# A change to a kernel

A Trainium2 kernel in raw Bass. Each change is traced through the code before it is run; then its result is given, and at the end why.

## The inputs

From the reference program:

~~~python
kernel_name = 'mk_macaron_d2_jaxref_r8_6f1f97'
~~~

The reference program's inputs, by name, type and shape:

~~~text
L0_attn_x: float32 [2, 512, 256]
L0_attn_w_qkv: float32 [256, 768]
L0_attn_w_out: float32 [256, 256]
L0_attn_ln_scale: float32 [16]
L0_attn_ln_bias: float32 [16]
L0_ffn_weight: float32 [256, 256]
L0_ffn_lora_A: float32 [8, 16, 256]
L0_ffn_lora_B: float32 [8, 256, 16]
L0_ffn_router_w: float32 [8, 256]
L1_attn_Wq: float32 [256, 256]
L1_attn_Wk: float32 [256, 256]
L1_attn_Wv: float32 [256, 256]
L1_attn_Wo: float32 [256, 256]
L1_attn_lambda_q1: float32 [8]
L1_attn_lambda_k1: float32 [8]
L1_attn_lambda_q2: float32 [8]
L1_attn_lambda_k2: float32 [8]
L1_attn_subln_weight: float32 [16]
L1_ffn_gate_w: float32 [32, 256]
L1_ffn_w1: float32 [32, 256, 176]
L1_ffn_w2: float32 [32, 176, 256]
L1_ffn_w3: float32 [32, 256, 176]
L1_ffn_sw1: float32 [256, 352]
L1_ffn_sw2: float32 [352, 256]
L1_ffn_sw3: float32 [256, 352]
~~~

## The kernel

This version passes the check below. Parts that the changes do not touch are left out, as marked.

~~~python
from contextlib import ExitStack
import concourse.bass as bass
from concourse import mybir
F32 = mybir.dt.float32
BF16 = mybir.dt.bfloat16
U32 = mybir.dt.uint32
ALU = mybir.AluOpType
ACT = mybir.ActivationFunctionType
AX_X = mybir.AxisListType.X
P = 128
B, N, D = 2, 512, 256
T = B * N // P
TB = N // P
C = D // P
# ... lines 15 to 19 left out
HD = 16
MU = 4
# ... lines 22 to 25 left out
NE, TOPK, CAP, INTER = 32, 6, 256, 176
IH = INTER // 2
IC = 64
IA = INTER - IC
EPAD = NE + 2
SI = 2 * INTER
ROW = D + 1 + NE
SLOTS = NE * CAP
NB = 4
# ... lines 35 to 42 left out
def macaron_kernel(nc, d, out):
    ctx = ExitStack()
    with ctx:
# ... lines 46 to 49 left out
        parts = [nc.dram_tensor(f"parts{n}", [2, B, D // w, KPARTS, w, N], BF16, kind="Internal").ap()
                 for n, w in enumerate((HD, HD // 2))]
# ... lines 52 to 55 left out
        XT = sb("XT", [P, C, B * N])
        V = sb("V", [P, T, D])
        W13 = sb("W13", [P, NE * C * 2 * INTER])
        WF = sb("WF", [P, C, FW - LE + LW])
        LB = sb("LB", [P, D])
        WA = sb("WA", [P, C, 4 * D])
        SW13 = V[:, :, :].rearrange("p t d -> p (t d)")[:, 0:C * 2 * SI].rearrange("p (c n) -> p c n", c=C)
        SW2 = sb("SW2", [P, 3, D])
        GW = sb("GW", [P, C, NE])
        stack_mem = sb("stack_mem", [P, 8192])
        e_mem = sb("e_mem", [P, 4096])
# ... lines 67 to 94 left out
        lgt = sb("lgt", [P, 2, P])
        s4 = sb("s4", [P, 4])
        hs1 = sb("hs1", [P, 2, 32])
        hs2 = sb("hs2", [P, 2, 32])
        hs3 = sb("hs3", [P, 2, 32])
        hs4 = sb("hs4", [P, 2, 32])
        rec = sb("rec", [P, 2, TB, MU])
        amap = sb("amap", [P, TB, MU, HD])
        nm = sb("nm", [P, 2, TB, MU])
        nmr = sb("nmr", [P, TB, MU])
        one = sb("one", [P, 1])
        turn = sb("turn", [P, 1])
        mp = sb("mp", [P, TB, 3, MU], BF16)
        mr = sb("mr", [3 * MU, N], BF16)
        m8 = sb("m8", [P, T])
        rs8 = sb("rs8", [P, T])
        pe_ = sb("pe", [P, T, EPAD])
        rep8 = sb("rep8", [P, T, 8])
        mkb = sb("mkb", [P, T, NE], BF16)
        s8 = sb("s8", [P, T, 8])
        s8z = sb("s8z", [P, T, 8])
        idx = sb("idx", [P, T, 8], U32)
        meta_w = sb("meta_w", [P, NB, 2])
        meta_i = sb("meta_i", [P, NB, 2], U32)
        PS = ctx.enter_context(nc.psum_tensor("PS", [P, 8, 512], F32))
        KS = [stack_mem[:, 2048 * r:2048 * r + 1024].bitcast(BF16).rearrange("p (m t) -> p m t", m=MU) for r in range(4)]
        QS = [stack_mem[:, 2048 * r + 1024:2048 * r + 2048].bitcast(BF16).rearrange("p (m t) -> p m t", m=MU) for r in range(4)]
        E = [e_mem[:, 2048 * r:2048 * r + 2048].rearrange("p (m t) -> p m t", m=MU) for r in range(2)]
# ... lines 123 to 130 stand in the diff
            x, h = r % 2, r // 2 % 2
            return slice(2 * x + h, 2 * x + h + 1)
        FULL = [e_mem[:, 3072 + 512 * r:3584 + 512 * r] for r in range(2)]
        EJ = [mem.rearrange("p (m t) -> p m t", m=MU) for mem in
              (stack_mem[:, 0:2048], stack_mem[:, 2048:4096], e_mem[:, 0:2048], e_mem[:, 2048:4096])]
        RT1 = [e_mem[:, 512 * r:512 * r + 512] for r in range(2)]
        RT2 = [e_mem[:, 1024 + 512 * r:1536 + 512 * r] for r in range(2)]
        ZS = [e_mem[:, 512 * g:512 * g + 512] for g in range(2)]
        ZF = [e_mem[:, 1024 + 512 * g:1536 + 512 * g] for g in range(2)]
        at = [0]
        def take(mem, n):
            at[0] += n
            return mem[:, at[0] - n:at[0]]
        ROUTE = (NE - NB) * C * 2 * INTER
        at[0] = ROUTE
        SRC = take(W13, T * ROW).rearrange("p (t r) -> p t r", t=T)
        rpe = take(W13, TB * EPAD).rearrange("p (t e) -> p t e", t=TB)
        mk = take(W13, TB * NE).rearrange("p (t e) -> p t e", t=TB)
        wt = take(W13, TB * NE).rearrange("p (t e) -> p t e", t=TB)
        at[0] = 0
        XB = [take(stack_mem, 2 * ROW).rearrange("p (s r) -> p s r", s=2) for _ in range(NB)]
        W2E = [take(stack_mem, 512).rearrange("p (i n) -> p i n", i=2) for _ in range(NB)]
        XBT = [take(stack_mem, 512).rearrange("p (c s) -> p c s", c=C) for _ in range(2)]
        OB = [take(stack_mem, 512).rearrange("p (s n) -> p s n", s=2) for _ in range(NB)]
        at[0] = 0
        HSH = [take(e_mem, SI) for _ in range(2)]
        GSH = [take(e_mem, SI) for _ in range(2)]
# ... lines 158 to 164 stand in the diff
        WFF = WF[:, :, :].rearrange("p c n -> p (c n)")
        rms = take(WFF, 4 * P).rearrange("p (k h) -> p k h", k=4)
        HSQ = [take(WFF, P).rearrange("p (t d) -> p t d", t=TB) for _ in range(2)]
        AHEAD = 28
        UNITS = 16
        SIDE_ROW = dict(xt0=200, xt1=204, out0=212, out1=216, ln0=236, ln1=240, route=256)
        def row_bank(z):
            return 3 + (z + sum(at_row <= z for at_row in SIDE_ROW.values())) % 3
        def side_bank(name):
            z = SIDE_ROW[name]
            return 3 + (z + sum(at_row < z for at_row in SIDE_ROW.values())) % 3
        FLOG = [PS[:, 2 * h + 1, P:2 * P].rearrange("p (t e) -> p t e", t=TB) for h in range(2)]
        LOG = [[PS[:, bank, P:2 * P].rearrange("p (t e) -> p t e", t=TB) for bank in banks] for banks in ((4, 6), (side_bank("route"), 6))]
        POS = [[PS[:, bank, o:o + TB * NE].rearrange("p (t e) -> p t e", t=TB) for bank, o in where]
               for where in (((5, 0), (7, 0)), ((side_bank("route"), 2 * P), (7, 0)))]
        LOGITS = ((4, 6), (side_bank("route"), 6))
        MT = PS[0:3 * MU, 7, 0:N // 2].bitcast(BF16)
        STORED = 16 * (3 + KPARTS)
        STACK = 16 * 2 * len(RUNS)
        names = """ident_in x_in0 x_in1 x_in2 x_in3 ffw_in attn0_in attn1_in shared_in sw13_in w13_in const_in lam_in
        pool_const init_rows dve_self pool_self final_store
        ln_var0 ln_rstd0 xn_ready0 xt_psum0 xt_ready0 ln_var1 ln_rstd1 xn_ready1 xt_psum1 xt_ready1
        ff_pad ff_log ff_lcopy ff_lt ff_shift ff_exp ff_a ff_acopy ff_g ff_gt ff_z ff_out ff_done
        a0_proj a0_v a0_rope a0_sum a0_mean a0_center a0_square a0_var a0_rstd a0_norm a0_full
        sp_psum sp_high sp_rest sp_mid sp_parts sp_stored00 sp_stored01 sp_stored10 sp_stored11
        u0_scores u0_square u0_far u0_masked u0_e u0_av u0_os u0_ot u0_rec u0_rows u0_va
        att_ready0 att_ready1 wo_psum0 wo_psum1 res_done0 res_done1
        a1_v_psum a1_v stack_pad01 stack_pad23 lam_sum lam_exp rms_var rms_rstd u1_sq u1_sum w13_tail
# ... lines 193 to 198 left out
        e_h e_silu e_g e_out e_ob pool_turn y_added0 y_added1 y_sum""".split()
        S = {n: sem(n) for n in names}
        stk = [sem(f"stack_in{r}") for r in range(4)]
        block = ctx.enter_context(nc.Block())
        def bc(ap, shape, dim):
            return ap.unsqueeze(dim).broadcast_to(shape)
        LN_TURN = [0, 1, 3, 4, 5, 7]
        @block.sync
        def _(sp):
            for q in range(4):
                sp.dma_start(X[:, 2 * q:2 * q + 2, :], d["x"][2 * P * q:2 * P * (q + 1), :]
                             .rearrange("(t p) d -> p t d", p=P)).then_inc(S[f"x_in{q}"], 16)
            sp.dma_start(ident[:, :], d["ident"]).then_inc(S["ident_in"], 16)
            sp.dma_start(WF[:, :, 0:FW], d["wf"]).then_inc(S["ffw_in"], 16)
            sp.dma_start(LB[:, :], d["lb"]).then_inc(S["ffw_in"], 16)
            for dst, src in ((mask, "mask"), (trif, "trif"), (slot0, "slot0"), (tok, "tok")):
                sp.dma_start(dst[:, :], d[src]).then_inc(S["const_in"], 16)
            for dst, src in ((rope_c, "rope_c"), (rope_s, "rope_s"), (empty, "empty")):
                sp.dma_start(dst[:, :, :], d[src]).then_inc(S["const_in"], 16)
            sp.dma_start(WA[:, :, :], d["wa0"]).then_inc(S["attn0_in"], 16)
            for j, name in enumerate(("ln_scale", "ln_bias")):
                sp.dma_start(lnsb[:, j:j + 1], bc(d[name], [P // HD, HD], 0)).then_inc(S["attn0_in"], 16)
            sp.dma_start(SW2[:, :, :], d["sw2"]).then_inc(S["shared_in"], 16)
            sp.dma_start(GW[:, :, :], d["gw"]).then_inc(S["shared_in"], 16)
            for j, name in enumerate(("lq1", "lk1", "lq2", "lk2")):
                sp.dma_start(lamv[:, j, :], bc(d[name], [P, 8], 0)).then_inc(S["lam_in"], 16)
            sp.dma_start(subw[:, :], bc(d["subln"], [P // HD, HD], 0)).then_inc(S["lam_in"], 16)
            slots = xbuf.rearrange("(e s p) r -> p e s r", s=2, p=P)
            sp.wait_ge(S["const_in"], 16 * 7)
            for s in range(2):
                sp.dma_start(slots[:, :, s, :], bc(empty[:, s, :], [P, NE, ROW], 1)).then_inc(S["init_rows"], 16)
# ... lines 230 to 235 stand in the diff
                    for dst, x, c in ((QS, 0, cq), (KS, 1, ck)):
                        src = parts[n][x, b, bass.ds(g * MU, MU), c:c + count, :, :]
                        sp.dma_start(dst[slot][w * first:w * (first + count), :, :],
                                     src.rearrange("m c i t -> (c i) m t")).then_inc(stk[slot], 16)
            def store_part(n, b, h, c):
                w = parts[n].shape[4]
                maps = slice(h * (P // w), (h + 1) * (P // w))
                for x in range(2):
                    ready = T + 4 * b + 2 * h + x + 1 if n else TB * (b + 1)
                    sp.wait_ge(S[("sp_high", "sp_mid", "sp_parts")[c]], ready)
                    for slot in range(c, KPARTS if x else 3, 3):
                        sp.dma_start(parts[n][x, b, maps, slot, :, :], PT[b][c][:, 2 * x + h, :])\
                            .then_inc(S[f"sp_stored{b}{h}"], 16)
            def parts_stored(n, b, h):
                sp.wait_ge(S[f"sp_stored{b}{h}"], STORED * (n + 1))
            def experts(n):
                def load(e, k, first=False):
                    if not (first and n == 0):
                        sp.wait_ge(S["e_meta"], n * NE + e - NB + 1)
                        sp.wait_ge(S["e_xbt_psum"], n * NE + e - NB + 1)
                        sp.wait_ge(S["e_out"], n * NE + e - NB + 1)
                    sp.dma_start(XB[k], xbuf[bass.ds(e * CAP, CAP), :].rearrange("(s p) r -> p s r", p=P))\
                        .then_inc(S[f"e_xb{k}"], 16)
                    sp.dma_start(W2E[k][0:IH, 0, :], d["w2"][bass.ds(e * IH, IH), 0:D]).then_inc(S[f"e_w2{k}"], 16)
                    sp.dma_start(W2E[k][IH:IA, 0, :], d["w2"][bass.ds(e * IH, IA - IH), D:]).then_inc(S[f"e_w2{k}"], 16)
                    for s in range(2):
                        sp.dma_start(W2E[k][s * IC:(s + 1) * IC, 1, :], d["w2"][bass.ds(e * IH + (IA - IH), IC), D:])\
                            .then_inc(S[f"e_w2{k}"], 16)
                for r in range(2):
# ... lines 265 to 271 stand in the diff
            def store_tiles(n):
                for t in range(T):
                    sp.wait_ge(S["s_y"], n * T + t + 1)
                    sp.dma_start(y_dram[n][0][t * P:(t + 1) * P, :], X[:, t, :]).then_inc(S["y_stored"], 16)
            def load_sum(n):
                for k, dst in enumerate((X, XN)):
                    sp.wait_ge(S[f"y_added{k}"], 16 * NE * (n + 1))
                    for q in range(4):
                        sp.dma_start(dst[:, 2 * q:2 * q + 2, :], y_dram[n][k][2 * P * q:2 * P * (q + 1), :]
                                     .rearrange("(t p) d -> p t d", p=P)).then_inc(S[f"x_in{q}"], 16)
            def store_half(n, b, h):
                for c in range(3):
                    store_part(n, b, h, c)
            def load_unit0(u):
                b, g = u // 4, u % 4
                if g % 2 == 0:
                    parts_stored(0, b, g // 2)
                if u >= 2:
                    sp.wait_ge(S["u0_scores"], 8 * u - 8)
                load_stack(0, 2 + u % 2, g, b)
            store_half(0, 0, 0)
            load_unit0(0)
            load_unit0(1)
            store_half(0, 0, 1)
            store_half(0, 1, 0)
            load_unit0(2)
# ... lines 298 to 308 stand in the diff
            sp.dma_start(WA[:, :, :], d["wa1"]).then_inc(S["attn1_in"], 16)
            store_tiles(0)
            experts(0)
            load_sum(0)
            for s in range(2):
                sp.dma_start(slots[:, :, s, D:], bc(empty[:, s, D:], [P, NE, ROW - D], 1)).then_inc(S["init_rows"], 16)
            def max_rows(u, slot):
                sp.wait_ge(S["u1_mr"], u + 1)
                sp.dma_start(QS[slot][96:99, :, :], mr[:, :]).then_inc(S["u1_mrow"], 16)
            def load_unit(u):
                load_stack(1, u % 4, u % 8, u // 8)
            store_half(1, 0, 0)
            parts_stored(1, 0, 0)
            load_unit(0)
            store_half(1, 0, 1)
            load_unit(1)
            load_unit(2)
            max_rows(0, 0)
            store_half(1, 1, 0)
            load_unit(3)
            max_rows(1, 1)
            store_half(1, 1, 1)
            for b in range(B):
                for h in range(2):
                    if b + h:
                        parts_stored(1, b, h)
            for u in range(UNITS - 4):
                sp.wait_ge(S["u1_scores"], 16 * u + 16)
# ... lines 337 to 344 stand in the diff
            sp.dma_start(SW13, d["sw13"]).then_inc(S["sw13_in"], 16)
            store_tiles(1)
            experts(1)
            load_sum(1)
            rows = out.rearrange("b n d -> (b n) d")
            for q in range(4):
                sp.wait_ge(S["y_sum"], 4 + q + 1)
                sp.dma_start(rows[2 * P * q:2 * P * (q + 1), :].rearrange("(t p) d -> p t d", p=P), X[:, 2 * q:2 * q + 2, :])\
                    .then_inc(S["final_store"], 16)
            sp.wait_ge(S["final_store"], 64)
        @block.tensor
        def _(pe):
            mm = nc.tensor.matmul
            def transpose_pair(turn, b, i, ready, value, bank=None):
                pe.wait_ge(ready, value)
                q = 2 * b + i
                for c in range(C):
                    for h in range(2):
                        o = c * 256 + h * P
                        last = nc.tensor.transpose(PS[:, q if bank is None else bank, o:o + P],
                                                   XN[:, 2 * q + h, c * P:(c + 1) * P], ident[:, :])
                last.then_inc(S[f"xt_psum{b}"], 1)
            def ln_pair(n, b, i, bank=None):
                transpose_pair(LN_TURN[n], b, i, S[f"xn_ready{b}"], TB * n + 2 * i + 2, bank)
            def ln_transposes(n, b):
                for i in range(2):
                    ln_pair(n, b, i)
            def xt_wait(turn, b, i):
# ... lines 373 to 375 left out
            def tile_logits(bank, b, weights):
                for c in range(C):
                    for i in range(TB):
                        last = mm(PS[32 * i:32 * i + 32, bank, 0:P], weights[:, c, :], xt(c, TB * b + i),
                                  start=(c == 0), stop=(c == C - 1), skip_group_check=True)
# ... lines 381 to 387 left out
            def ff_lora(n, b):
                for c in range(C):
                    last = mm(PS[:, 2 * b, :], WF[:, c, D:D + LE * RANK], XT[:, c, b * N:(b + 1) * N],
                              start=(c == 0), stop=(c == C - 1))
# ... lines 392 to 398 left out
            def ff_base(b):
                for i in range(TB):
                    for c in range(C):
                        mm(PS[:, 4 + 2 * b + i // 2, (i % 2) * D:(i % 2 + 1) * D], xt(c, TB * b + i), WF[:, c, 0:D],
                           start=(i % 2 == 0 and c == 0), stop=False, skip_group_check=True)
            def ff_add(n, b):
                pe.wait_ge(S["ff_z"], 2 * n + b + 1)
                for i in range(TB):
                    last = mm(PS[:, 4 + 2 * b + i // 2, (i % 2) * D:(i % 2 + 1) * D], ZS[b][:, i * P:(i + 1) * P], LB[:, :],
                              start=False, stop=True, skip_group_check=True)
# ... lines 409 to 430 left out
            def out_tile(k, b, i, h, bank=None):
                xt_wait(2 + 4 * k, b, i)
                for c in range(C):
                    last = mm(PS[:, 4 + 2 * b + i if bank is None else bank, h * D:(h + 1) * D], xt(c, TB * b + 2 * i + h), WA[:, c, 3 * D:],
                              start=(c == 0), stop=(c == C - 1))
# ... lines 436 to 479 left out
            def attn0():
# ... lines 481 to 483 left out
                for s in range(T + 3):
# ... lines 485 to 487 left out
                    if s < T:
# ... lines 489 to 492 left out
                        for o, lo, hi in ((4, 0, 2 * D), (5, 2 * D, 3 * D)):
                            for c in range(C):
                                last = mm(PS[:, o + 2 * (s % 2), 0:hi - lo], xt(c, s), WA[:, c, lo:hi],
                                          start=(c == 0), stop=(c == C - 1))
# ... lines 497 to 506 left out
                def scores(u, j, hp):
# ... lines 508 to 517 left out
                    for k in range(2):
                        m = 2 * hp + k
                        last = mm(PS[:, bank + k, 0:N - j * P], KS[slot][:, m, j * P:(j + 1) * P],
                                  QS[slot][:, m, j * P:N], start=True, stop=True)
                    last.then_inc(S["u0_scores"], 1)
                def av(u, j):
# ... lines 524 to 529 left out
                    for m in range(MU):
                        last = mm(PS[32 * m:32 * m + 32, 6, j * P:N], VA[:, u % 2, j, m, :],
                                  EJ[j][:, m, 0:N - j * P], start=(j == 0), stop=(j == TB - 1),
                                  skip_group_check=True)
# ... lines 534 to 569 left out
            def positions(n, h):
                pe.wait_ge(S[f"g_mask{h}"], n + 1)
                for i in range(TB):
                    t = TB * h + i
                    for k in range(t + 1):
                        last = mm(POS[n][h][:, i, :], (ones if k < t else tri)[:, :], mkb[:, k, :],
                                  start=(k == 0), stop=(k == t))
                last.then_inc(S[f"g_pos{h}"], 1)
            def first_half(n, t):
                q = n * T + t
                for k in range(2):
                    if t >= 2:
                        pe.wait_ge(S["s_g"], q - 1)
                    for c in range(C):
                        last = mm(PS[:, 2 * k + t % 2, 0:SI], xt(c, t), SW13[:, c, k * SI:(k + 1) * SI],
                                  start=(c == 0), stop=(c == C - 1))
                last.then_inc(S["s_h"], 1)
            def shared(n):
                def second_half(t):
# ... lines 589 to 592 left out
                    for k in range(3):
                        w = min(P, SI - k * P)
                        last = nc.tensor.transpose(PS[0:w, 4, k * P:(k + 1) * P], GSH[t % 2][:, k * P:k * P + w], ident[:, :])
                    last.then_inc(S["s_gt_psum"], 1)
                    pe.wait_ge(S["s_gt"], q + 1)
                    if t >= 1:
                        pe.wait_ge(S["s_y"], q)
                    for k in range(3):
                        w = min(P, SI - k * P)
                        last = mm(PS[:, 5, 0:D], GTS[0:w, k, :], SW2[0:w, k, :], start=(k == 0), stop=(k == 2))
                    last.then_inc(S["s_out"], 1)
                if n == 0:
                    pe.wait_ge(S["sw13_in"], 16)
                    first_half(0, 0)
                    first_half(0, 1)
                    positions(0, 1)
                pe.wait_ge(S["g_weight0"], n + 1)
                for t in range(T):
                    second_half(t)
                    if t + 2 < T:
                        first_half(n, t + 2)
            def experts(n):
                def turn_x(e, k, h, fresh=False):
                    pe.wait_ge(S[f"e_xb{k}"], 16 * (NE // NB) * n + 16 * (h + 1))
                    if not fresh:
                        pe.wait_ge(S["e_xbt"], NE * n + e - 1)
                    for c in range(C):
                        for s in range(2):
                            last = nc.tensor.transpose(PS[:, k % 2, c * 256 + s * P:c * 256 + (s + 1) * P],
                                                       XB[k][:, s, c * P:(c + 1) * P], ident[:, :])
                    last.then_inc(S["e_xbt_psum"], 1)
# ... lines 624 to 646 stand in the diff
                    pe.wait_ge(S[f"e_w2{k}"], 64 * (NE // NB) * n + 64 * (h + 1))
                    if not fresh:
                        pe.wait_ge(S["e_ob"], NE * n + e)
                    for s in range(2):
                        mm(PS[:, 6 + s, 0:D], GEA[k % 2][0:IA, s * P:(s + 1) * P], W2E[k][0:IA, 0, :], start=True, stop=False)
                    for s in range(2):
                        rows = slice(s * IC, (s + 1) * IC)
                        last = mm(PS[:, 6 + s, 0:D], GEC[k % 2][rows, :], W2E[k][rows, 1, :], start=False, stop=True)
# ... lines 655 to 671 stand in the diff
                    for k in range(NB):
                        step(NB * h + k, k, h)
                for k in range(NB):
                    step(NE - NB + k, k, NE // NB - 1, last=True)
                down(NE - 1, NB - 1, NE // NB - 1, False)
            def attn1():
                ln_transposes(4, 0)
                pe.wait_ge(S["attn1_in"], 16)
                for r in range(8):
                    b, half, x = r // 4, r // 2 % 2, r % 2
                    if r == 4:
                        ln_transposes(4, 1)
                    xt_wait(LN_TURN[4], b, 1)
                    if r >= 2:
                        pe.wait_ge(S["sp_rest"], T + r - 1)
                    for c in range(C):
                        last = mm(PS[:, 6 + r % 2, :], WA[:, c, x * D + half * P:x * D + (half + 1) * P],
                                  XT[:, c, b * N:(b + 1) * N], start=(c == 0), stop=(c == C - 1))
                    last.then_inc(S["sp_psum"], 1)
                def project_v(t):
                    if t >= 2:
                        pe.wait_ge(S["a1_v"], t - 1)
                    for c in range(C):
                        last = mm(PS[:, t % 2, 0:D], xt(c, t), WA[:, c, 2 * D:3 * D], start=(c == 0), stop=(c == C - 1))
                    last.then_inc(S["a1_v_psum"], 1)
                def bank_free(bank, z, side=None):
                    for back in range(z - 1, max(z - 4, -1), -1):
                        for name, ready, value in (("xt0", "xt_ready0", 13), ("xt1", "xt_ready0", 14), ("out0", "res_done0", 3),
# ... lines 700 to 706 left out
                def row_scores(z):
# ... lines 708 to 712 left out
                    mm(PS[:, row_bank(z), :], QS[slot][0:96, x % MU, x // MU * P:(x // MU + 1) * P], KS[slot][0:96, x % MU, :],
# ... lines 714 to 722 left out
                def av(u, j):
                    pe.wait_ge(S["u1_exp"], 16 * u + 4 * j + 4)
                    for m in range(MU):
                        last = mm(PS[32 * m:32 * m + 32, 6, :], VA[:, u % 2, j, m // 2, :], E[j % 2][:, m, :],
                                  start=(j == 0), stop=(j == TB - 1), skip_group_check=True)
# ... lines 728 to 760 left out
                def unit(u):
                    pe.wait_ge(S["u1_mrow"], 16 * u + 16)
                    pe.wait_ge(S["u1_va"], u + 1)
                    for j in range(TB):
# ... lines 765 to 772 left out
                        for m in range(MU):
# ... lines 774 to 776 left out
                            mm(PS[:, y % 3, :], KS[u % 4][0:99, m, j * P:(j + 1) * P], QS[u % 4][0:99, m, :],
# ... lines 778 to 819 left out
        def _(dve):
# ... lines 821 to 826 left out
            def add_sums(n, q):
                dve.wait_ge(S[f"x_in{q}"], 16 * (3 + 2 * n))
                pair = slice(2 * q, 2 * q + 2)
                v.tensor_tensor(X[:, pair, :], X[:, pair, :], XN[:, pair, :], ALU.add).then_inc(S["y_sum"], 1)
            def moments(n, b):
                tiles = slice(TB * b, TB * b + TB)
# ... lines 833 to 1029 left out
            def shift(n, h):
                t4 = slice(TB * h, TB * h + TB)
# ... lines 1032 to 1034 left out
            def choose(n, h):
                t4 = slice(TB * h, TB * h + TB)
# ... lines 1037 to 1049 left out
            def place(n, h):
                t4 = slice(TB * h, TB * h + TB)
                dve.wait_ge(S[f"g_pos{h}"], n + 1)
                ch.link(v.scalar_tensor_tensor(mk[:, :, :], POS[n][h], float(CAP), mk[:, :, :], ALU.is_lt, ALU.mult))
# ... lines 1054 to 1066 left out
            def shared(n):
                def gate(t):
                    q = n * T + t
                    dve.wait_ge(S["s_silu"], q + 1)
                    if t >= 2:
                        dve.wait_ge(S["s_gt_psum"], q - 1)
                    v.tensor_tensor(GSH[t % 2], HSH[t % 2], PS[:, 2 + t % 2, 0:SI], ALU.mult).then_inc(S["s_g"], 1)
                def add(t):
                    dve.wait_ge(S["s_out"], n * T + t + 1)
                    v.scalar_tensor_tensor(X[:, t, :], PS[:, 5, 0:D], 0.5, X[:, t, :], ALU.mult, ALU.add)\
                        .then_inc(S["s_y"], 1)
                gate(0)
                gate(1)
                for t in range(T):
                    add(t)
                    if t + 2 < T:
                        gate(t + 2)
            def experts(n):
                def turned(e, k, fresh=False):
                    dve.wait_ge(S["e_xbt_psum"], NE * n + e + 1)
                    if not fresh:
                        dve.wait_ge(S["e_h"], 2 * (NE * n + e) - 2)
                    v.tensor_copy(XBT[k % 2], PS[:, k % 2, :].rearrange("p (c s) -> p c s", c=C)).then_inc(S["e_xbt"], 1)
                def step(e, k, h, first=False, last=False):
                    dve.wait_ge(S[f"e_xb{k}"], 16 * (NE // NB) * n + 16 * (h + 1))
                    if not first:
                        dve.wait_ge(S[f"y_added{k % 2}"], 32 * (NE // 2 * n + 2 * h + k // 2 - 1))
                        dve.wait_ge(S["e_ob"], NE * n + e - NB + 1)
                    v.tensor_scalar(meta_w[:, k, :], XB[k][:, :, bass.ds(D + 1 + e, 1)].rearrange("p s o -> p (s o)"),
                                    0.5, None, ALU.mult)
                    v.tensor_copy(meta_i[:, k, :], XB[k][:, :, D]).then_inc(S["e_meta"], 1)
                    if not (last and k == NB - 1):
# ... lines 1099 to 1108 stand in the diff
                with dve.Fori(1, NE // NB - 1) as h:
                    for k in range(NB):
                        step(NB * h + k, k, h)
                for k in range(NB):
                    step(NE - NB + k, k, NE // NB - 1, last=True)
            def attn1():
                for b in range(B):
                    for q in (2 * b, 2 * b + 1):
                        add_sums(0, q)
                        dve.wait_ge(S["y_sum"], q + 1)
                        last = stats(q)
                    ch.link(last)
                    moments(4, b)
                    norm(4, b)
                for r in range(8):
                    rest(T + r, r % 2, PS[:, 6 + r % 2:7 + r % 2, :], PT[r // 4][0][:, qk_part(r), :], 1)
                def maximum(z):
                    w, x = z // 16, z % 16
                    if x == 0 and w >= 2:
                        dve.wait_ge(S["u1_split"], w - 1)
                    dve.wait_ge(S["u1_max"], z + 1)
                    v.tensor_reduce(nm[:, w % 2, x // MU, x % MU:x % MU + 1], PS[:, row_bank(z), :],
                                    AX_X, ALU.max, negate=True).then_inc(S["u1_maxed"], 1)
                def head_rows(b, g):
                    return XN[:, TB * b:TB * b + TB, g * 32:(g + 1) * 32]
                def head_sums(b, g):
                    for k in range(2):
                        last = v.tensor_reduce(rms[:, k, :].rearrange("p (t h) -> p t h", t=T)[:, TB * b:TB * b + TB, 2 * g:2 * g + 2],
# ... lines 1137 to 1146 left out
                def inverse_rms(b):
                    h = slice(TB * 16 * b, TB * 16 * (b + 1))
# ... lines 1149 to 1152 left out
                def scale_rows(b):
                    h = slice(TB * 16 * b, TB * 16 * (b + 1))
# ... lines 1155 to 1158 left out
                    for q in (2 * b, 2 * b + 1):
                        h = slice(32 * q, 32 * q + 32)
# ... lines 1161 to 1235 left out
        def _(act):
            act_fn = nc.scalar.activation
            def evacuate_pair(turn, b, i, bank, scale=1.0):
                act.wait_ge(S[f"xt_psum{b}"], 2 * turn + i + 1)
                q = 2 * b + i
                act_fn(XT[:, :, q * 256:(q + 1) * 256], PS[:, bank, :].rearrange("p (c t) -> p c t", c=C), ACT.Copy,
# ... lines 1242 to 1245 left out
            def deviation(n, b):
                tiles = slice(TB * b, TB * b + TB)
                act.wait_ge(S[f"ln_var{b}"], n + 1)
                act_fn(rstd[:, tiles], rv[:, tiles], ACT.Sqrt).then_inc(S[f"ln_rstd{b}"], 1)
            def ff_copy_logits(n, b):
                act.wait_ge(S["ff_log"], 2 * n + b + 1)
                act_fn(lgt[:, b, :], PS[:, 2 * b + 1, 0:P], ACT.Copy).then_inc(S["ff_lcopy"], 1)
            def ff_exp(n, b):
                act.wait_ge(S["ff_shift"], 2 * n + b + 1)
                act_fn(ep[:, :, 0:LE], el[:, :, :], ACT.Exp).then_inc(S["ff_exp"], 1)
            def ff_copy_lora(n, b):
                act.wait_ge(S["ff_a"], 2 * n + b + 1)
                act_fn(ZF[b], PS[:, 2 * b, :], ACT.Copy).then_inc(S["ff_acopy"], 1)
# ... lines 1259 to 1274 left out
            def copy_logits(n, h):
                act.wait_ge(S[f"g_log{h}"], n + 1)
                act_fn(lgt[:, h, :], PS[:, LOGITS[n][h], 0:P], ACT.Copy).then_inc(S[f"g_lcopy{h}"], 1)
            def exp(n, h):
                probs = pe_[:, TB * h:TB * h + TB, 0:NE]
                act.wait_ge(S[f"g_shift{h}"], n + 1)
                act_fn(probs, probs, ACT.Exp).then_inc(S[f"g_exp{h}"], 1)
            def copy_rows(h):
                for t in range(TB * h, TB * h + TB):
                    act_fn(SRC[:, t, 0:D], XN[:, t, :], ACT.Copy).then_inc(S["g_copy"], 1)
            def post0():
# ... lines 1286 to 1306 left out
                act_fn(lam[:, 1:3], m4[:, 0:2], ACT.Exp).then_inc(S["lam_exp"], 1)
# ... lines 1308 to 1316 left out
            def split_high(q, dst, full):
                act_fn(dst, full, ACT.Copy).then_inc(S["sp_high"], 1)
            def split_mid(q, r, dst, n):
                act.wait_ge(S["sp_rest"], q + 1)
                act_fn(dst, R1[r].rearrange("p (x t) -> p x t", x=n), ACT.Copy).then_inc(S["sp_mid"], 1)
            def attn0():
                act.wait_ge(S["attn0_in"], 48)
                for s in range(T + 4):
                    if s < T:
                        act.wait_ge(S["a0_proj"], s + 1)
                        act_fn(V[:, s, :], PS[:, 5 + 2 * (s % 2), 0:D], ACT.Copy).then_inc(S["a0_v"], 1)
# ... lines 1328 to 1330 left out
                    if 0 <= t < T:
# ... lines 1332 to 1334 left out
                        act_fn(FULL[t % 2], PS[:, t % 2, :], ACT.Identity, bias=lnsb[:, 1:2], scale=lnsb[:, 0:1])\
# ... lines 1336 to 1340 left out
                    if 0 <= t < T:
# ... lines 1342 to 1344 left out
                        act_fn(SQ[t % 2], Y4[t % 4], ACT.Square).then_inc(S["a0_square"], 1)
                    t = s - 2
                    if 0 <= t < T:
# ... lines 1348 to 1350 left out
                        act_fn(hs4[:, t % 2, :], hs3[:, t % 2, :], ACT.Sqrt).then_inc(S["a0_rstd"], 1)
# ... lines 1352 to 1354 left out
                def output(u):
# ... lines 1356 to 1358 left out
                    act_fn(OS[:, u % 2, :], PS[:, 6, :], ACT.Copy).then_inc(S["u0_os"], 1)
                for u in range(8):
                    for j in range(TB):
                        if u == 0 and j == 1:
                            act.wait_ge(S["sp_parts"], T)
                        for hp in range(2):
# ... lines 1365 to 1369 left out
                            act_fn(EJ[j][:, 2 * hp:2 * hp + 2, 0:N - j * P], PS[:, bank:bank + 2, 0:N - j * P],
                                   ACT.Square).then_inc(S["u0_square"], 1)
                        if j == 1:
# ... lines 1373 to 1376 left out
                            act_fn(far, far, ACT.Square).then_inc(S["u0_far"], 1)
# ... lines 1378 to 1380 left out
            def shared(n):
                def silu(t):
                    q = n * T + t
                    act.wait_ge(S["s_h"], q + 1)
                    if t >= 2:
                        act.wait_ge(S["s_g"], q - 1)
                    act_fn(HSH[t % 2], PS[:, t % 2, 0:SI], ACT.Silu).then_inc(S["s_silu"], 1)
                silu(0)
                silu(1)
                for t in range(T):
                    q = n * T + t
                    act.wait_ge(S["s_gt_psum"], q + 1)
                    if t:
                        act.wait_ge(S["s_out"], q)
                    act_fn(GTS[:, 0:2, :], PS[:, 4, 0:2 * P].rearrange("p (k t) -> p k t", k=2), ACT.Copy)
                    act_fn(GTS[0:SI - 2 * P, 2, :], PS[0:SI - 2 * P, 4, 2 * P:3 * P], ACT.Copy).then_inc(S["s_gt"], 1)
                    if t + 2 < T:
                        silu(t + 2)
            def experts(n):
                def weigh(e, k, h, fresh):
                    act.wait_ge(S["e_out"], NE * n + e + 1)
                    act.wait_ge(S["e_meta"], NE * n + e + 1)
                    if not fresh:
                        act.wait_ge(S[f"y_added{k % 2}"], 32 * (NE // 2 * n + 2 * h + k // 2 - 1))
                    for s in range(2):
                        last = act_fn(OB[k][:, s, :], PS[:, 6 + s, 0:D], ACT.Copy, scale=meta_w[:, k, s:s + 1])
                    last.then_inc(S["e_ob"], 1)
                def step(e, k, h, first=False, fresh_h=False):
                    before = k - 1 if k else NB - 1
# ... lines 1410 to 1417 stand in the diff
                    step(k, k, 0, True)
                for k in range(NB):
                    step(NB + k, k, 1, fresh_h=True)
                with act.Fori(2, NE // NB) as h:
                    for k in range(NB):
                        step(NB * h + k, k, h)
                weigh(NE - 1, NB - 1, NE // NB - 1, False)
            def attn1():
                act.wait_ge(S["e_xbt_psum"], NE)
                act.wait_ge(S["e_meta"], NE)
                act_fn(stack_mem[64:96, 0:4096], ident[64:96, 0:1].broadcast_to([32, 4096]), ACT.Copy)
                for r in range(2):
                    last = act_fn(KS[r][96:128, :, :].rearrange("p m t -> p (m t)"), one[96:128, 0:1].broadcast_to([32, MU * N]),
                                  ACT.Copy)
                last.then_inc(S["stack_pad01"], 1)
                deviation(4, 0)
                evacuate_xt(LN_TURN[4], 0)
                deviation(4, 1)
                def mid_part(r):
                    split_mid(T + r, r % 2, PT[r // 4][1][:, qk_part(r), :], 1)
                for r in range(9):
                    if r == 4:
                        evacuate_xt(LN_TURN[4], 1)
                    if r == 2:
                        mid_part(1)
                    if r < 8:
                        act.wait_ge(S["sp_psum"], T + r + 1)
# ... lines 1445 to 1447 left out
                for r in (2, 3):
                    last = act_fn(KS[r][96:128, :, :].rearrange("p m t -> p (m t)"), one[96:128, 0:1].broadcast_to([32, MU * N]),
                                  ACT.Copy)
                last.then_inc(S["stack_pad23"], 1)
                act_fn(lam[:, 4:5], one[:, 0:1], ACT.Exp)
                def copy_v(t):
                    act.wait_ge(S["a1_v_psum"], t + 1)
                    act_fn(V[:, t, :], PS[:, t % 2, 0:D], ACT.Copy).then_inc(S["a1_v"], 1)
                def max_rows(w):
# ... lines 1457 to 1459 left out
                    act_fn(mr[:, :], MT, ACT.Copy).then_inc(S["u1_mr"], 1)
                def output(u):
# ... lines 1462 to 1464 left out
                    act_fn(OS[:, u % 2, :], PS[:, 6, :], ACT.Copy).then_inc(S["u1_os"], 1)
                def rms_root(b):
                    h = slice(TB * 16 * b, TB * 16 * (b + 1))
                    act.wait_ge(S["rms_var"], b + 1)
                    act_fn(rms[:, 0:2, h], rms[:, 0:2, h], ACT.Sqrt).then_inc(S["rms_rstd"], 1)
# ... lines 1470 to 1489 left out
                def unit(u):
                    for j in range(TB):
                        if 4 * u + j >= 2:
                            act.wait_ge(S["u1_av"], 4 * u + j - 1)
                        for m in range(MU):
                            y = 16 * u + 4 * j + m
                            act.wait_ge(S["u1_scores"], y + 1)
                            act_fn(E[j % 2][:, m, :], PS[:, y % 3, :], ACT.Exp, scale=SCALE1).then_inc(S["u1_exp"], 1)
# ... lines 1498 to 1521 left out
        def _(pool):
# ... lines 1523 to 1540 left out
            def attn0():
                for s in range(T + 4):
# ... lines 1543 to 1554 left out
                    if 0 <= t < T:
                        cols = slice((t % TB) * P, (t % TB + 1) * P)
                        split_low(t, t % 2, PT[t // TB][1][:, :, cols], PT[t // TB][2][:, :, cols], 4)
                pool.wait_ge(S["a0_v"], T)
                for u in range(8):
# ... lines 1560 to 1562 left out
                    src = V[:, TB * b:TB * b + TB, g * (MU * HD):(g + 1) * (MU * HD)].rearrange("p i (m e) -> p i m e", m=MU)
                    p.tensor_tensor(VA[:, par, :, :, 0:HD], src, one[:, :].unsqueeze(2).unsqueeze(3)
# ... lines 1565 to 1575 left out
            def experts(n):
                def add(e, k, h, first=False):
                    if not (first and n == 0 and k == 0):
                        pool.wait_ge(S["pool_turn"], NE * n + e)
                    pool.wait_ge(S["e_ob"], NE * n + e + 1)
                    if not (first and k < 2):
# ... lines 1582 to 1593 left out
            def attn1():
# ... lines 1595 to 1599 left out
                def stage_v(u):
# ... lines 1601 to 1603 left out
                    src = V[:, TB * b:TB * b + TB, g * 32:(g + 1) * 32].rearrange("p i (m e) -> p i m e", m=2)
                    p.tensor_tensor(VA[:, par, :, 0:2, 0:HD], src, one[:, :].unsqueeze(2).unsqueeze(3)
# ... lines 1606 to 1646 left out
def kernel(**inputs):
# ... lines 1648 to 1665 left out
    w13 = np.concatenate([i["L1_ffn_w1"], i["L1_ffn_w3"]], 2)
    arrays["w13"] = w13.reshape(NE, C, P, 2 * INTER).transpose(2, 0, 1, 3).reshape(P, -1)
    arrays["w2"] = i["L1_ffn_w2"].reshape(NE, 2, IH, D).transpose(0, 2, 1, 3).reshape(NE * IH, 2 * D)
    arrays["sw13"] = rows(np.concatenate([i["L1_ffn_sw1"], i["L1_ffn_sw3"]], 1))
    arrays["sw2"] = rows(np.concatenate([i["L1_ffn_sw2"], np.zeros((3 * P - SI, D), f)], 0))
# ... lines 1671 to 1673 left out
    arrays["slot0"] = np.tile(np.arange(NE, dtype=f) * CAP + 1, (P, 1))
# ... lines 1675 to 1690 left out
~~~

## The check

Each version is built for the chip and then run in the instruction-level simulator with its race detector on. The run must end, and the outputs must be finite and agree with the reference within bounds. A version can fail by a data race, a semaphore race, a deadlock, NaN or inf, wrong values, a read of memory that it has not written, or a refusal by the build. The simulator fills memory that was never written with NaN and refuses most reads of bytes that still belong to an earlier tile. The race detector takes semaphore waits and drains, with what follows from them, as order. Queue order serves between TensorE's matmuls and transposes, except in the row-tile case below; on another engine it does not order a compute instruction's write after an earlier compute instruction's read, whatever the distance. It also counts as data races, when nothing orders them, two engines on one PSUM bank and 32-partition quadrant, reads included; two matmuls from different row tiles of one tiling mode into one bank and quadrant; and two Pool instructions in which different Q7 cores both read or both write the same 16 partitions, the cores being counted from each operand's start partition. A wait on an engine's compute instruction covers its earlier compute instructions. Most reads of SBUF or PSUM bytes last written under another tensor's name are refused, padding included.

## Change 1, to the kernel above

~~~diff
--- before.py
+++ after.py
@@ -123,8 +123,8 @@
         Y4 = [stack_mem[:, 512 * r:512 * r + 512] for r in range(4)]
         SQ = [stack_mem[:, 2048 + 512 * r:2560 + 512 * r] for r in range(2)]
         R1 = [W13[:, 6144 + 512 * r:6656 + 512 * r] for r in range(2)]
-        SCRATCH = 7168
-        PIECES = 8
+        SCRATCH = 21
+        PIECES = 7
         PT = [[W13[:, 1024 * (3 * b + c):1024 * (3 * b + c + 1)].bitcast(BF16).rearrange("p (x t) -> p x t", x=4)
                for c in range(3)] for b in range(B)]
         def qk_part(r):
@@ -158,7 +158,7 @@
         GTS = take(e_mem, 3 * P).rearrange("p (k t) -> p k t", k=3)
         at[0] = 0
         HEA = [take(e_mem, CAP) for _ in range(2)]
-        HEC = [take(e_mem, P) for _ in range(2)]
+        HEC = [take(e_mem, CAP)[0:IC, :] for _ in range(2)]
         GEA = [take(e_mem, CAP) for _ in range(2)]
         GEC = [take(e_mem, P) for _ in range(2)]
         at[0] = 0
@@ -230,6 +230,11 @@
             for n in range(2):
                 sp.dma_start(y_dram[n][1].rearrange("(t p) d -> p t d", p=P), bc(empty[:, 0, 0:D], [P, T, D], 1))\
                     .then_inc(S["init_rows"], 16)
+            def load_weights(lo, hi, name):
+                dst = W13[:, lo * SI:hi * SI].rearrange("p (k n) -> p k n", n=SI)
+                src = d["w13"][:, lo * SI:hi * SI].rearrange("p (k n) -> p k n", n=SI)
+                for to, at_col, width in ((0, 0, INTER), (INTER, INTER + IA, IC), (INTER + IC, INTER, IA)):
+                    sp.dma_start(dst[:, :, to:to + width], src[:, :, at_col:at_col + width]).then_inc(S[name], 16)
             def load_stack(n, slot, g, b):
                 w = parts[n].shape[4]
                 for first, count, cq, ck in RUNS:
@@ -265,7 +270,7 @@
                     sp.wait_ge(S[f"g_scatter{r}"], (n + 1) * 4 * TOPK * 16)
                 for k in range(NB):
                     load(k, k, True)
-                sp.dma_start(W13[:, ROUTE:], d["w13"][:, ROUTE:]).then_inc(S["w13_tail"], 16)
+                load_weights(ROUTE // SI, NE * C, "w13_tail")
                 with sp.Fori(1, NE // NB) as h:
                     for k in range(NB):
                         load(NB * h + k, k)
@@ -298,11 +303,8 @@
             store_half(0, 1, 1)
             for u in range(3, 8):
                 load_unit0(u)
-            sp.dma_start(W13[:, 0:SCRATCH], d["w13"][:, 0:SCRATCH]).then_inc(S["w13_in"], 16)
-            q = (ROUTE - SCRATCH) // 2
-            for j in range(2):
-                cols = slice(SCRATCH + j * q, SCRATCH + (j + 1) * q)
-                sp.dma_start(W13[:, cols], d["w13"][:, cols]).then_inc(S["w13_in"], 16)
+            load_weights(0, SCRATCH, "w13_in")
+            load_weights(SCRATCH, ROUTE // SI, "w13_in")
             for b in range(B):
                 sp.wait_ge(S[f"wo_psum{b}"], 2)
             sp.dma_start(SW13, d["sw13"]).then_inc(S["sw13_in"], 16)
@@ -337,8 +339,7 @@
                 load_unit(u + 4)
                 max_rows(u + 2, (u + 2) % 4)
                 if u < PIECES:
-                    q = SCRATCH // PIECES
-                    sp.dma_start(W13[:, u * q:(u + 1) * q], d["w13"][:, u * q:(u + 1) * q]).then_inc(S["w13_in"], 16)
+                    load_weights(u * SCRATCH // PIECES, (u + 1) * SCRATCH // PIECES, "w13_in")
             max_rows(14, 2)
             max_rows(15, 3)
             sp.wait_ge(S["u1_va"], UNITS)
@@ -624,23 +625,20 @@
                 def weights(e, c, lo, width):
                     at_e = e * (C * SI) + c * SI + lo
                     return W13[:, at_e:at_e + width]
-                def up_last(e, k, fresh):
+                def up(e, k, fresh):
                     pe.wait_ge(S["e_xbt"], NE * n + e + 1)
                     if e == NE - NB:
-                        pe.wait_ge(S["w13_tail"], 16 * (n + 1))
+                        pe.wait_ge(S["w13_tail"], 48 * (n + 1))
                     if not fresh:
                         pe.wait_ge(S["e_g"], 2 * (NE * n + e) - 2)
-                    for x in range(2):
+                    for x, lo in enumerate((0, INTER + IC)):
                         for c in range(C):
-                            for t in range(2):
-                                mm(PS[t * IC:(t + 1) * IC, 2 + 2 * (k % 2) + x, CAP:CAP + P],
-                                   weights(e, c, x * INTER + IA, IC), XBT[k % 2][:, c, t * P:(t + 1) * P],
-                                   start=(c == 0), stop=(c == C - 1), skip_group_check=True)
-                def up(e, k):
-                    for x in range(2):
-                        for c in range(C):
-                            last = mm(PS[:, 2 + 2 * (k % 2) + x, 0:CAP], weights(e, c, x * INTER, P), XBT[k % 2][:, c, :],
-                                      start=(c == 0), stop=(c == C - 1), skip_group_check=True)
+                            last = mm(PS[0:IA, 2 + 2 * (k % 2) + x, 0:CAP], weights(e, c, lo, IA), XBT[k % 2][:, c, :],
+                                      start=(c == 0), stop=(c == C - 1))
+                        if x == 0:
+                            for c in range(C):
+                                last = mm(PS[:, 2 + 2 * (k % 2), CAP:2 * CAP], weights(e, c, IA, P), XBT[k % 2][:, c, :],
+                                          start=(c == 0), stop=(c == C - 1))
                         last.then_inc(S["e_h"], 1)
                 def down(e, k, h, fresh):
                     pe.wait_ge(S["e_g"], 2 * (NE * n + e) + 2)
@@ -655,17 +653,14 @@
                     last.then_inc(S["e_out"], 1)
                 def step(e, k, h, first=False, last=False):
                     before, after = k - 1 if k else NB - 1, (k + 1) % NB
-                    up(e, k)
+                    up(e, k, first and k < 2)
                     if not (last and k == NB - 1):
                         turn_x(e + 1, after, h + (k + 1) // NB, first and k == 0)
                     if not (first and k == 0):
                         down(e - 1, before, h if k else h - 1, first and k == 1)
-                    if not (last and k == NB - 1):
-                        up_last(e + 1, after, first and k == 0)
-                pe.wait_ge(S["w13_in"], 48 + 16 * PIECES * n)
+                pe.wait_ge(S["w13_in"], 96 + 48 * PIECES * n)
                 pe.wait_ge(S["s_y"], T * (n + 1))
                 turn_x(0, 0, 0, True)
-                up_last(0, 0, True)
                 for k in range(NB):
                     step(k, k, 0, first=True)
                 for h in range(1, NE // NB - 1):
@@ -1099,10 +1094,14 @@
                         turned(e + 1, k + 1, first and k == 0)
                     if not (first and k < 2):
                         dve.wait_ge(S["e_out"], NE * n + e - 1)
-                    for x, (dst, src, cols) in enumerate(((GEA, HEA, slice(0, CAP)), (GEC, HEC, slice(CAP, CAP + P)))):
-                        dve.wait_ge(S["e_silu"], 2 * (NE * n + e) + x + 1)
-                        dve.wait_ge(S["e_h"], 2 * (NE * n + e) + 2)
-                        v.tensor_tensor(dst[k % 2], src[k % 2], PS[:, 3 + 2 * (k % 2), cols], ALU.mult).then_inc(S["e_g"], 1)
+                    dve.wait_ge(S["e_silu"], 2 * (NE * n + e) + 2)
+                    for x in range(2):
+                        last_c = v.tensor_tensor(GEC[k % 2][x * IC:(x + 1) * IC, :], HEC[k % 2][:, x * P:(x + 1) * P],
+                                                 PS[IC:2 * IC, 2 + 2 * (k % 2), CAP + x * P:CAP + (x + 1) * P], ALU.mult)
+                    last_c.then_inc(S["e_g"], 1)
+                    dve.wait_ge(S["e_h"], 2 * (NE * n + e) + 2)
+                    v.tensor_tensor(GEA[k % 2][0:IA, :], HEA[k % 2][0:IA, :], PS[0:IA, 3 + 2 * (k % 2), 0:CAP], ALU.mult)\
+                        .then_inc(S["e_g"], 1)
                 turned(0, 0, True)
                 for k in range(NB):
                     step(k, k, 0, first=True)
@@ -1410,8 +1409,8 @@
                     act.wait_ge(S["e_h"], 2 * (NE * n + e) + 1)
                     if not (first and k < 2):
                         act.wait_ge(S["e_g"], 2 * (NE * n + e) - 2)
-                    for dst, cols in ((HEA, slice(0, CAP)), (HEC, slice(CAP, CAP + P))):
-                        act_fn(dst[k % 2], PS[:, 2 + 2 * (k % 2), cols], ACT.Silu).then_inc(S["e_silu"], 1)
+                    act_fn(HEC[k % 2], PS[0:IC, 2 + 2 * (k % 2), CAP:2 * CAP], ACT.Silu).then_inc(S["e_silu"], 1)
+                    act_fn(HEA[k % 2][0:IA, :], PS[0:IA, 2 + 2 * (k % 2), 0:CAP], ACT.Silu).then_inc(S["e_silu"], 1)
                     if not (first and k == 0):
                         weigh(e - 1, before, h if k else h - 1, first or (fresh_h and k == 0))
                 for k in range(NB):
~~~

### Trace

1. Hunks in order.
 - SCRATCH goes 7168 columns → 21 blocks, PIECES 8 → 7.
 - HEC becomes `take(e_mem, CAP)[0:IC, :]`, shape [64,256] twice. GEA and GEC move up in e_mem.
 - New `load_weights` makes three DMAs per call, permuting columns within each 352-column block.
 - The tail load uses it on `w13_tail`. The first load uses it twice on `w13_in`. The per-unit pieces use it too.
 - PE: `up_last` is folded into `up`; the PSUM layout of banks 2 to 5 changes; `w13_tail` and `w13_in` wait values change.
 - DVE: two GEC products, then one GEA product.
 - ACT: HEC silu first, then HEA.

2. Constants. INTER=176, IA=112, IC=64, SI=352, C=2, NE=32, CAP=256. ROUTE = 28·2·352 = 19712, so `ROUTE // SI` = 56 and `NE * C` = 64. Both splits are exact. SCRATCH is 21·352 = 7392 columns; piece u covers blocks 3u to 3u+3, so u=0 is 0:1056 and u=6 is 6336:7392. Nothing is left uncovered.

3. Column map. The pairs are (0,0,176), (176,288,64) and (240,176,112). A block in SBUF is therefore w1[0:176], w3[112:176], w3[0:112], filling 0:352 with no overlap between the three DMAs. `weights(e, c, 0, 112)` gives w1 rows 0:112. `weights(e, c, IA, P)` covers 112:240, which is w1[112:176] on output partitions 0:64 and w3[112:176] on 64:128. `weights(e, c, INTER + IC, IA)` starts at 240 and gives w3[0:112]. All three loaders use this map, so no expert has the old layout.

4. Does the scratch reload cross live data? PT occupies W13 0:6144 and R1 6144:7168. In attn0, `load_unit0(6)` has waited for the stored parts of b=1, h=1, and the stores wait on sp_parts, before `load_weights(0, SCRATCH, ...)`. In attn1, the `parts_stored(1, b, h)` waits precede the unit loop. The extra columns 7168:7392 are rewritten with the same values at u=6. Their readers, the matmuls of experts(0), lie earlier on PE than the scores covered by `u1_scores`. The first DMA into them was waited on by PE at `w13_in`. Ordered.

5. Semaphore totals. w13_in: two calls give 6·16 = 96, matching 96 + 0. By n=1, 7 pieces add 336, giving 432 = 96 + 48·7. The piece DMAs come on SP after experts(0), so they cannot meet the wait for 96. w13_tail: 48 per n, and the wait is `48 * (n + 1)`. The full sum is always required, as the Trainium skill's page on DMA demands for completion. The wait stands in `up` at e=28, the first to use block 56. Whether a left-out line also waits on w13_in is not shown.

6. e_mem space. HEA 0:512, HEC 512:1024, GEA 1024:1536, GEC 1536:1792, out of 4096. The old layout ended at 1536. HSH is 0:704, GSH 704:1408, GTS 1408:1792. Can ACT write HEC[0] (512:768) while PE reads GSH or DVE reads HSH? ACT waits e_h ≥ 2e+1. PE issues that increment after `pe.wait_ge(S["s_y"], T * (n + 1))`, which covers every earlier DVE gate, and after its own transposes. DVE writes GEC over GTS only after e_silu, which follows e_h, hence after PE's GTS matmuls. Later, E[0] covers 0:2048 and is written by ACT after attn1 scores, behind down(31) in PE's order. The added 256 columns open no gap.

7. PE `up` in PSUM, e=0,k=0: bank 2 partitions 0:112 columns 0:256, start then stop; next bank 2 partitions 0:128 columns 256:512, start then stop; then e_h=1. Bank 3 partitions 0:112 follow; e_h=2. Does the second start damage the first group? It clears written-bits of the bank, but the first group already holds both c products, and the Trainium skill (PSUM page) says only bits are cleared, not data. The groups are sequential, so dropping `skip_group_check` leaves no open group. Bank size: 512 fp32, exactly filled. All operands sit on 128 rows, so no row tiles arise.

8. Reuse of banks. e=2 writes banks 2 and 3 after e_g ≥ 2·2−2 = 2: both increments of e=0 on DVE. DVE had waited e_silu ≥ 2 for e=0, so ACT's reads are also done. For e=1, fresh, banks 4 and 5: ACT's reads of bank 4 are behind s_gt and DVE's of bank 5 behind s_y. Middle, e=17: e_g ≥ 32, all of e=15. Last, e=31,k=3: e_g ≥ 60, all of e=29, banks 4/5. Good.

9. Bank sharing of ACT and DVE. DVE now reads bank 2+2(k%2), which ACT also reads; ACT's HEA read touches quadrants 0 to 3 and DVE's partitions 64:128 touch 2 and 3. `dve.wait_ge(S["e_silu"], 2 * (NE * n + e) + 2)` waits for both activations, so there is no collision. While ACT reads bank 2, PE writes bank 3, a separate bank. DVE reads bank 3 only after e_h ≥ 2e+2. The next step's matmuls use the other bank pair.

10. DVE operand legality. `HEC[k % 2][:, x * P:(x + 1) * P]` is [64,128] from SBUF partition 0, `PS[IC:2 * IC, ..., CAP + x*P: ...]` is [64,128] from PSUM partition 64, and the output is GEC partitions 0:64 or 64:128. Only one input is PSUM, and only one is SBUF, so the skill's rule about two SBUF inputs starting in different quadrants is not touched. Starts are 0 or 64 with 64 partitions. That page's held model lets input and output quadrants differ between instructions; it names no ban on an output in another quadrant.

11. Values. HEC holds silu(w1 rows 112:176) for 256 slots; times w3 on partitions 64:128 at the same slots; GEC rows x·64 hold slots x·128 onward. `down` reads `GEC[k % 2][rows, :]` with `W2E[k][rows, 1, :]`, the last 64 rows of w2 twice. Consistent. GEA is written only on 0:112 and read as `[0:IA]`; nothing reads 112:128.

12. Overwrite of HEC and GEC. ACT e waits e_g ≥ 2e−2, so DVE e−2 is done with the same slot. DVE e waits e_out ≥ e−1, so down(e−2) has read GEC and GEA. The unsignalled first GEC product is covered by the increment on `last_c`. `down` waits for 2e+2, both increments.

13. XBT. turned(e+1) waits e_h ≥ 2e, which is the x=1 increment of up(e−1), issued after all of its XBT reads including the C part. up(e) waits e_xbt ≥ e+1.

14. Deadlock. PE step e: up(e) needs turned(e) (DVE step e−1, early) and DVE e−2. turn_x(e+1) waits e_xbt ≥ e. down(e−1) needs DVE e−1, which needs ACT e−1 and up(e−1), both earlier. DVE e needs turn_x(e+1), issued by PE before down(e−1), and e_out ≥ e−1, meaning down(e−2), from PE step e−1. No cycle. At e=31 turn_x is skipped and the final down follows. Removing the initial `up_last(0, 0, True)` takes away its wait on e_xbt, which `up(0)` now holds.

15. Weighing. No fault is found in layout, counts or order. The riskiest new access is DVE reading the bank that ACT also reads, closed by the e_silu wait for 2e+2; next is the partition-shifting product, for which no rule forbids the operands. The forecast is a pass.

Verdict before the run: it passes the check (chance of passing: 88 in 100).

### Result

The version passed the check. It also gave the right result on a Trainium2 chip.

## Why change 1 passed

A near version failed with a data race:

~~~text
PsumBankConflict: PSUM bank conflict (core 0): DVE READ(PS) and the earlier Activation READ(PS) both use PSUM bank 2, partitions 64-95, and nothing orders them: the earlier instruction is Activation instruction #207 and engine DVE is only synchronized with Activation instructions through #206.
Prior Instruction I-7860 : ACT Activation out=[dt.float32@e_mem_set:[[4096, 112], [1, 256]]] in=[dt.float32@PS_set+1024:[[4096, 112], [1, 256]], 0, 1, 0] func=ActivationFunctionType.Silu  update:S[e_silu]++1
[cut]
~~~

From that version to this one:

~~~diff
--- before.py
+++ after.py
@@ -1095,10 +1095,9 @@
                     if not (first and k < 2):
                         dve.wait_ge(S["e_out"], NE * n + e - 1)
-                    dve.wait_ge(S["e_silu"], 2 * (NE * n + e) + 1)
+                    dve.wait_ge(S["e_silu"], 2 * (NE * n + e) + 2)
                     for x in range(2):
                         last_c = v.tensor_tensor(GEC[k % 2][x * IC:(x + 1) * IC, :], HEC[k % 2][:, x * P:(x + 1) * P],
                                                  PS[IC:2 * IC, 2 + 2 * (k % 2), CAP + x * P:CAP + (x + 1) * P], ALU.mult)
                     last_c.then_inc(S["e_g"], 1)
-                    dve.wait_ge(S["e_silu"], 2 * (NE * n + e) + 2)
                     dve.wait_ge(S["e_h"], 2 * (NE * n + e) + 2)
                     v.tensor_tensor(GEA[k % 2][0:IA, :], HEA[k % 2][0:IA, :], PS[0:IA, 3 + 2 * (k % 2), 0:CAP], ALU.mult)\
~~~

The tightest place is PSUM bank `2 + 2 * (k % 2)`. The change packs w1's last 64 rows (partitions 0:64) and w3's last 64 (64:128) into columns `CAP:2 * CAP`. DVE therefore now reads a bank that ACT also reads. Before, DVE's products read only bank `3 + 2 * (k % 2)`.

ACT issues the HEC silu first, then the HEA silu over partitions 0:112, which touches quadrants 2 and 3, where DVE reads `PS[IC:2 * IC, ...]`. Different columns and read against read do not help: the check counts two engines on one bank and quadrant, and the Trainium skill's PSUM page says the same of the chip. `dve.wait_ge(S["e_silu"], 2 * (NE * n + e) + 2)` stands before both GEC products, so both ACT reads are finished.

The near version waited there only for `2 * (NE * n + e) + 1`, which is the HEC silu. Its message names bank 2, partitions 64-95, and Activation #207, printed as a 112-partition Silu at `PS_set+1024`: the HEA silu, with DVE synchronized through #206. The DVE instruction's entry is cut, but of DVE's expert products only the GEC products read bank `2 + 2 * (k % 2)`, and in the near version the wait for 2e+2 stood after them, before the GEA product.

The simulator run passed, and the chip run gave the right result.

The trace in hindsight. Step 9 decided it: it found ACT and DVE on one bank with quadrants 2 and 3 in common, and closed this with the wait for 2e+2, which the near version has only after the GEC products. The recount agrees: 6·16 = 96, 96 + 7·48 = 432, blocks 56 to 64 for the tail, GEC at 1536:1792. Step 4 on R1's last use and step 5 on further `w13_in` waits rest partly on left-out lines. The result settles step 10's doubt: the product with inputs starting at partitions 0 and 64 and output at 0 or 64 is accepted and gives right values on the chip.

To carry over. When operands of two engines are packed into one PSUM bank, check by quadrant that the second engine waits for every access of the first to that bank, not only for the one that produces its data.
